# A change to a kernel

A Trainium2 kernel in raw Bass. Each change is traced through the code before it is run; then its result is given, and at the end why.

## The inputs

The reference program's inputs, by name, type and shape:

~~~text
x: float32 [3125, 160]
src: int32 [103125]
dst: int32 [103125]
edge_attr_4: float32 [103125, 4]
edge_attr_64: float32 [103125, 64]
node_vec1: float32 [3125, 1]
L0_gnn_lin1_ws: float32 [64, 64]
L0_gnn_lin1_wv: float32 [32, 32]
L0_gnn_fc_w1: float32 [64, 64]
L0_gnn_fc_w2: float32 [64, 224]
L0_gnn_sc_ws: float32 [64, 96]
L0_gnn_sc_wv: float32 [32, 32]
L0_gnn_lin2_ws: float32 [96, 96]
L0_gnn_lin2_wv: float32 [128, 32]
L1_gnn_W1: float32 [64, 64]
L1_gnn_W2: float32 [32, 64]
L1_gnn_W3: float32 [64, 32]
L1_gnn_W4: float32 [32, 32]
L1_gnn_W5: float32 [32, 32]
L1_gnn_Ws: float32 [64, 64]
L1_gnn_Wv: float32 [32, 32]
~~~

## The kernel

This version passes the check below. Parts that the changes do not touch are left out, as marked.

~~~python
import numpy as np
from contextlib import ExitStack
import concourse.bass as bass
# ... lines 4 to 9 stand in the diff
RMAX = bass.bass_isa.ReduceOp.max
P = 128
N = 3125
E = 103125
NT = -(-N // P)
NPAD = NT * P
S_CH, V_CH = 64, 32
VC = 3 * V_CH
D = S_CH + VC
W_N = 2 * S_CH + 3 * V_CH
S_OUT = 96
PRE = S_OUT + VC
TILES = 7
CHUNKS = ((0, 4), (4, 7))
GROUP = TILES * P
UNROLL = 4
GROUPS = -(-E // GROUP)
ITERS = GROUPS // UNROLL
assert GROUPS == ITERS * UNROLL
E_PAD = GROUPS * GROUP
REAL = -(-E // P) - (GROUPS - 1) * TILES
SHORT = tuple(tuple(u == UNROLL - 1 and REAL <= a for a, b in CHUNKS) for u in range(UNROLL))
TOP, LOW = (0, 1, 4, 5), (2, 3, 6)
HID = len(TOP) * P
HALVES = 2
PAIR = UNROLL // HALVES
WIN = 32
ACC_W = NPAD + WIN
EPS = 1e-5
BLOCKS = 14
MSG = BLOCKS * WIN
# ... lines 41 to 46 left out
ROWS = (S_OUT, D // 2)
PLANES_OF = (((1, 3, 4), tuple(range(PLANES[0]))), (tuple(range(PLANES[1])),) * 2)
BATCH = 5
ROOT_AT = (2, 7, 12, 17)
ROOTS = (0, 18, NT)
# ... lines 52 to 60 stand in the diff
assert LEAD == PERIOD - 1
ROW_TILES = (2, 2)
# ... lines 63 to 66 left out
RAW = TILES + CHUNKS[0][1]
RAW_SLOTS = 4
# ... lines 69 to 71 left out
def build(nc, x, node_vec, x_node, src_idx, src_rows0, src_rows1, src_by_row, node_id, dst_idx, edge_sh, edge_feat, ident, iota, lin_sc, lin_sc_scale,
          fc1, fc2, big0, big0_scale, l1_pair, l1_pair_scale, l1_out, l1_out_scale, out):
    table = [nc.dram_tensor(f"node_table_{l}", (NPAD, D), F32, kind="Internal").ap() for l in range(2)]
# ... lines 75 to 79 left out
    with ctx:
        def sb(name, shape, dt=F32):
            return ctx.enter_context(nc.sbuf_tensor(name, shape, dt))
        def ps(name, shape):
# ... lines 84 to 102 stand in the diff
        span = sb("span", [1, GROUPS])
        place = sb("place", [1, GROUPS])
        place_i = sb("place_i", [1, GROUPS], I32)
        turns_f = sb("turns_f", [1, 1])
        turns_i = sb("turns_i", [1, 3], I32)
# ... lines 108 to 110 left out
        warm = sb("warm", [P, 1])
        ident_sb = sb("ident_sb", [P, P])
# ... lines 113 to 119 stand in the diff
        raw_var = sb("raw_var", [P, RAW, 2])
        raw_k = sb("raw_k", [P, RAW])
# ... lines 122 to 132 left out
        shift = sb("shift", [P, NT])
        sig = sb("sig", [P, 4, S_OUT])
        val = sb("val", [P, 4, D])
        g = sb("g", [P, UNROLL * TILES + 2, D])
# ... lines 137 to 148 stand in the diff
        big0_k = prod[:, 0, :, :].rearrange("p t c -> p (t c)")[:, 0:PLANES[0] * PRE].rearrange("p (m c) -> p m c", c=PRE)
        w_ps = ps("w_ps", [P, 2, 4, 256])
        banks = w_ps[:].rearrange("p h t c -> p (h t c)").rearrange("p (b c) -> p b c", c=512)
        hid_ps = ps("hid_ps", [P, HID])
        sums = ps("sums", [P, 2, 512])
        mixed = ps("mixed", [P, 512])
# ... lines 155 to 160 stand in the diff
        x_in = [sem(f"x_in{b}") for b in range(len(batches))]
        dst_in = sem("dst_in")
# ... lines 163 to 225 left out
        h1_ready = sem("h1_ready")
        h1_by_dve = sem("h1_by_dve")
        scaled = sem("scaled")
        rows1_out = sem("rows1_out")
        added = sem("added")
        weights_ready = sem("weights_ready")
# ... lines 232 to 237 stand in the diff
        pieces = [range(*ends) for ends in PIECES]
        by_dve = [tiles for tiles in pieces if tiles[0] >= BY_ACT]
        thirds = [range(t, min(t + THIRD, NT)) for t in range(0, NT, THIRD)]
# ... lines 241 to 247 stand in the diff
            for t in tiles:
                last = nc.vector.bn_stats(stats[:, t, :], X[:, t, :])
            last.then_inc(stats_done, 1)
            dve.wait_ge(stats_done, n + 1)
            for t in tiles:
                last = nc.vector.bn_aggr(mean_var[:, t, :], stats[:, t, :])
            last.then_inc(var_done, 1)
# ... lines 255 to 526 left out
        def edge_layer(layer):
# ... lines 528 to 533 left out
            gathered = [[sem(L + f"gathered{u}{h}") for h in range(len(CHUNKS))] for u in range(UNROLL)]
            hid_done = sem(L + "hid_done")
            silu_done = sem(L + "silu_done")
            w_done = sem(L + "w_done")
            prod_done = sem(L + "prod_done")
            hot_done = sem(L + "hot_done")
            sel_done = sem(L + "sel_done")
            agg_done = sem(L + "agg_done")
            turn_done = sem(L + "turn_done")
            lin2_done = sem(L + "lin2_done")
            lin2_copied = sem(L + "lin2_copied")
            acc_done = sem(L + "acc_done")
            gather_begun = sem(L + "gather_begun")
# ... lines 547 to 575 stand in the diff
                total = eng.value_load(turns_i[0:1, 2:3], min_val=1, max_val=-(-N // WIN))
                return eng.Fori(0, total)
            def pass_over(eng, r):
                end = eng.snap(GROUPS * r + GROUPS)
                eng.wait_ge(acc_done, end)
                eng.sem_inc(pass_left, 1)
# ... lines 582 to 602 left out
            def slot(p, u, j):
                if u == UNROLL - 1 and j >= CHUNKS[1][0] and 0 <= p < ROW_TILES[layer]:
                    n = j - CHUNKS[1][0]
                    return (UNROLL * TILES - 3 + 2 * n) if p == 0 else (UNROLL * TILES - 2 + n)
                return u * TILES + j
            def by_row_at(p, u, j):
                return j == TILES - 1 and u == UNROLL - 1 and 0 <= p < ROW_TILES[layer]
# ... lines 610 to 619 left out
            def begin_rows(eng, i, f, e, again):
                if again:
                    eng.wait_ge(prod_done if own_weights else agg_done, eng.snap((2 if own_weights else 1) * UNROLL * f))
                eng.wait_ge(by_row_in[layer][i], eng.snap(16 * e + 16))
                eng.sem_inc(pass_left, 1)
            def sync(sp):
# ... lines 626 to 628 left out
                with passes(sp) as r:
                    q = sp.snap(ITERS * r)
                    sp.wait_ge((rows_out, rows1_out)[layer], 16 * (len(HEAD_PIECES), len(pieces))[layer])
                    sp.sem_inc(pass_left, 1)
# ... lines 633 to 635 left out
                    with sp.Fori(1, PERIODS) as k:
                        e = sp.snap(PERIODS * r + k)
                        for part in range(PERIOD):
                            it = sp.snap(PERIOD * k + part)
# ... lines 640 to 646 stand in the diff
                                sp.dma_start(g[:, 0:RAW, :].rearrange("p t c -> p (t c)"), first_rows).then_inc(first_landed, 16)
                                sp.wait_ge(first_landed, sp.snap(16 * r + 16))
                                sp.sem_inc(first_back, 1)
# ... lines 650 to 656 left out
                    sp.wait_ge(named_in[layer], end)
                    rows_end(sp, 0, r)
            def rows_end(eng, i, r):
                eng.wait_ge(by_row_in[layer][i], eng.snap(16 * PERIODS * r + 16 * (PERIODS + 1)))
                eng.sem_inc(pass_left, 1)
# ... lines 662 to 671 stand in the diff
                if part == PERIOD - 1:
                    load_by_row(sp, 0, k + 1)
            def more_feat(sp, f, it, h):
                if own_weights:
                    used = sp.snap(UNROLL * f + (h + 1) * PAIR)
                    sp.wait_ge(hid_done, used)
                    if isinstance(it, int):
# ... lines 679 to 687 stand in the diff
                brought = own_weights and u * TILES + CHUNKS[h][1] <= RAW
                if brought and isinstance(it, int) and it == 0:
                    eng.wait_ge(first_ready, u * TILES + CHUNKS[h][1])
                    eng.wait_ge(first_back, eng.snap(pass_of[eng] + 1))
                    return
                turns = eng.snap((ITERS - 1) * pass_of[eng] + it) if SHORT[u][h] or brought else f
                eng.wait_ge(gathered[u][h], ours * turns + (0 if brought else ours))
            def gpsimd(pool):
                def gather(f, it, u):
                    skip = max(0, min(RAW - u * TILES, TILES)) if own_weights and it == 0 else 0
                    if skip == TILES:
                        return
                    if own_weights and it == 1 and u == 0:
                        pool.wait_ge(first_out, 16)
                    if it:
                        used = pool.snap((2 if own_weights else 1) * (UNROLL * f + (u + 1 - UNROLL)))
# ... lines 704 to 719 stand in the diff
                    pool.sem_inc(gather_begun, 1)
                    for it in range(ITERS):
                        f = pool.snap(q + it)
                        for u in range(UNROLL):
                            gather(f, it, u)
                    if own_weights:
                        for h, (a, b) in enumerate(RAW_SETS):
                            pool.wait_ge(raw_in[h], 16 * (b - a))
                        nc.gpsimd.tensor_tensor(pool_sb[:, 1:2], pool_sb[:, 0:1], pool_sb[:, 0:1], ALU.add).then_inc(pool_set, 1)
                        pool.wait_ge(pool_set, pool.snap(r + 2))
                        pool.sem_inc(pool_seen, 1)
                    pass_over(pool, r)
            def scalar(act):
                def silu(f, o, s):
                    act.wait_ge(hid_done, UNROLL * f + (o + 1))
                    if s is None or s >= 2:
                        act.wait_ge(w_done, 2 * UNROLL * f + (2 * o - 2))
                    nc.scalar.activation(hid[:, o % 2, :], hid_ps[:], ACT.Silu,
                                         scale=float(S_CH) ** -0.5).then_inc(silu_done, 1)
# ... lines 739 to 753 stand in the diff
                    part = (p + 1) % PERIOD
                    tile = e if part else e + 1
                    n = part * UNROLL + o
                    shares = SHARES[layer]
# ... lines 758 to 763 left out
                def stage(f, it, o, s, p, e, k):
                    if own_weights:
                        if s == GROUPS - 1:
# ... lines 767 to 781 stand in the diff
                        if s is None or s + 1 < GROUPS:
# ... lines 783 to 788 stand in the diff
                with passes(act) as r:
                    stages(act, r, stage, GROUPS + 2)
                    if ROW_TILES[layer] == 2:
                        rows_end(act, 1, r)
            def vector(dve):
                def select(f, it, o, s):
                    if s is None or s >= 2:
                        dve.wait_ge(agg_done, UNROLL * f + (o - 1))
# ... lines 797 to 800 left out
                    nc.vector.tensor_tensor(hot[:, 0:n, :], steps.unsqueeze(1).to_broadcast([P, n, WIN]),
                                            rel[:, at].unsqueeze(2).to_broadcast([P, n, WIN]),
                                            ALU.is_equal).then_inc(hot_done, 1)
                    dve.wait_ge(hot_done, UNROLL * f + (o + 1))
                    nc.vector.tensor_tensor(sel[:, o % 2, 0:n, :].rearrange("p t (k n) -> p t k n", k=4),
# ... lines 806 to 831 stand in the diff
                    b = min(b, tiles_of(s))
                    n = b - a
                    w = w_ps[:, h, 0:n, :]
                    at = [slot(p, u, j) for j in range(a, b)]
# ... lines 836 to 857 left out
                def turn(f, o, s):
                    dve.wait_ge(agg_done, UNROLL * f + (o + 1))
                    if o % UNROLL == 0 and s != 0:
                        dve.wait_ge(lin2_done, f)
                    nc.vector.transpose(turned_all[:, o % UNROLL, 0:planes, :].rearrange("p c n -> p (c n)"),
                                        sums[:, o % 2, 0:width]).then_inc(turn_done, 1)
                def accumulate(f, it, some, end):
                    at = it if end else it - 1
                    bases = [dve.value_load(place_i[0:1, bass.ds(UNROLL * at + o, 1)], min_val=0, max_val=NPAD) for o in some]
                    for o, base in zip(some, bases):
# ... lines 868 to 872 left out
                        nc.vector.tensor_tensor(to, to, lin_out[:, :, o * WIN:(o + 1) * WIN], ALU.add).then_inc(acc_done, 1)
                def stage(f, it, o, s, p, e, k):
                    if s == 0:
                        dve.wait_ge(node_id_in, 16)
                        if own_weights:
                            dve.wait_ge(named_in[layer], 16 * f + 16)
# ... lines 879 to 889 stand in the diff
                            products(f, it, o, 0, s, p, e)
                            if tiles_of(s) == TILES:
                                products(f, it, o, 1, s, p, e)
                            if o == UNROLL - 1 and s != GROUPS - 1:
                                if s == GROUPS - 1 - UNROLL:
                                    dve.wait_ge(named_in[layer], 16 * f + 32)
# ... lines 896 to 904 stand in the diff
                    if o >= UNROLL:
                        if o == UNROLL + 1:
                            accumulate(f, it, range(UNROLL), 1)
                    elif o >= 2 and (s is None or UNROLL <= s < GROUPS - 2):
# ... lines 909 to 915 left out
            def tensor(pe):
# ... lines 917 to 924 left out
                def edge_weights(f, o, h, s):
                    if h == 0:
                        pe.wait_ge(silu_done, UNROLL * f + (o + 1))
                    if s is None or s >= 1:
                        pe.wait_ge(prod_done, 2 * UNROLL * f + (2 * o + h - 1))
                    a, b = CHUNKS[h]
                    for j in range(2):
                        for part, k in ((TOP, 0), (LOW, 1)):
                            if 2 * h + j < len(part) and part[2 * h + j] < tiles_of(s):
                                at = slice(k * S_CH, (k + 1) * S_CH)
                                last = nc.tensor.matmul(w_ps[:, h, part[2 * h + j] - a, 0:W_N],
                                                        hid[at, o % 2, (2 * h + j) * P:(2 * h + j + 1) * P], fc2_sb[at, :],
                                                        tile_position=(k * S_CH, 0), start=True, stop=True)
                    last.then_inc(w_done, 1 if tiles_of(s) == TILES else 2)
                def aggregate(f, it, o, s, p, e):
                    n = tiles_of(s)
# ... lines 941 to 947 stand in the diff
                    for j in range(n):
                        if not own_weights and j in (a for a, b in CHUNKS):
# ... lines 950 to 957 stand in the diff
                        if own_weights:
                            for k in range(4):
                                c, step = PLANE_AT[k]
                                at = slice(k * WIN, (k + 1) * WIN)
                                row = prod[:, o % 2, j, c * WIN:c * WIN + step * width]
                                row = row.rearrange("p (m s n) -> p m s n", s=step, n=WIN)[:, :, 0, :]
                                last = nc.tensor.matmul(sums[at, o % 2, 0:width].rearrange("p (m n) -> p m n", n=WIN),
                                                        sel[:, o % 2, j, at], row,
                                                        tile_position=(0, k * WIN), **first_last)
                        else:
# ... lines 968 to 979 stand in the diff
                    pe.wait_ge(turn_done, UNROLL * f + UNROLL * end)
                    for r in range(2):
                        of = PLANES_OF[layer][r]
                        for m in of:
                            last = nc.tensor.matmul(lin_ps[:, r, :].rearrange("p (u n) -> p u n", n=WIN),
                                                    big[:, m, r * rows_of:(r + 1) * rows_of], turned_all[:, :, m, :],
                                                    start=(m == of[0]), stop=(m == of[-1]))
                    last.then_inc(lin2_done, 1)
                def stage(f, it, o, s, p, e, k):
# ... lines 989 to 1000 stand in the diff
                        if s == 0:
                            hidden(f, 0, 0)
                        if s is None or s < GROUPS:
# ... lines 1004 to 1023 left out
        def tensor_mid(pe):
# ... lines 1025 to 1033 left out
            for m in range(PLANES[1]):
# ... lines 1035 to 1039 left out
                last.then_inc(comp_done, 1)
            pe.wait_ge(comp_copied, PLANES[1])
        def scalar_mid(act):
# ... lines 1043 to 1049 left out
            for t in range(NT):
                gate(t)
            root(act, parts[0], 0, var1_step, root1_done)
            act.wait_ge(norm1_ready, 1)
# ... lines 1054 to 1059 stand in the diff
                nc.scalar.activation(big1_sb[:, m, :], banks[:, m % BANKS, 0:D], ACT.Copy).then_inc(comp_copied, 1)
        def vector_mid(dve):
            n = 0
            for t in range(NT + 2):
# ... lines 1064 to 1078 left out
                if u >= 0:
                    dve.wait_ge(x_ready, u + 1)
                    last = nc.vector.bn_stats(stats[:, u, :], X[:, u, :])
                    if u == parts[n][-1]:
# ... lines 1083 to 1086 left out
                        last.then_inc(var1_step, 1)
                        n += 1
            n = 0
            for i, own in enumerate(by_dve):
# ... lines 1091 to 1094 left out
                for u in own:
                    last = nc.vector.tensor_scalar(H[:, u, :], X[:, u, :], rstd[:, u:u + 1], shift[:, u:u + 1], ALU.mult, ALU.add)
                last.then_inc(scaled, 1)
                dve.wait_ge(scaled, i + 1)
                at = slice(own[0], own[-1] + 1)
                nc.vector.tensor_scalar(H[:, at, :], H[:, at, :], 0.0, None, ALU.max).then_inc(h1_by_dve, 1)
            assert n == len(parts)
            dve.wait_ge(h1_by_dve, len(by_dve))
# ... lines 1103 to 1119 stand in the diff
                    sp.wait_ge(h1_ready, tiles[-1] + 1)
                else:
                    sp.wait_ge(h1_by_dve, by_dve.index(tiles) + 1)
                sp.dma_start(table_v[1][:, at, :], H[:, at, :]).then_inc(rows1_out, 16)
        def tensor_tail(pe):
            for b, tiles in enumerate(thirds):
                if b >= BANKS:
                    pe.wait_ge(y_ready, b - BANKS + 1)
                for t in tiles:
                    for r in range(2):
                        c = (t - tiles[0]) * D + r * ROWS[1]
                        last = nc.tensor.transpose(banks[:, b % BANKS, c:c + ROWS[1]], acc[1][:, r, t * P:(t + 1) * P],
                                                   ident_sb[0:ROWS[1], 0:ROWS[1]])
                last.then_inc(node1_done, 1)
# ... lines 1134 to 1192 left out
    def put(k, at, half, to, weights):
        full[k, at[half], :, to] = weights
# ... lines 1195 to 1198 left out
        a, b, own = (i + 1) % 3, (i + 2) % 3, slice(S_OUT + i, PRE, 3)
# ... lines 1200 to 1252 left out
def kernel(x, src, dst, edge_attr_4, edge_attr_64, node_vec1, L0_gnn_lin1_ws, L0_gnn_lin1_wv, L0_gnn_fc_w1,
# ... lines 1254 to 1262 left out
    e_src, e_dst, e_sh = pad(src, E_PAD), pad(dst, E_PAD, "edge"), pad(edge_attr_4, E_PAD)
    by_tile = pad(edge_attr_64, E_PAD).reshape(GROUPS, TILES, P, S_CH).transpose(0, 3, 1, 2)
    feat = np.zeros((GROUPS, 2, S_CH, len(TOP), P), np.float32)
    feat[:, 0] = by_tile[:, :, TOP]
    feat[:, 1, :, 0:len(LOW)] = by_tile[:, :, LOW]
    feat = feat.reshape(GROUPS // PAIR, PAIR, P, HID).transpose(0, 2, 1, 3).reshape(GROUPS // PAIR, P, PAIR * HID)
# ... lines 1269 to 1278 left out
    k_v = 64.0 ** -0.5 * 16.0 ** -0.5 * 128.0 ** -0.5
    ks = np.concatenate([_ones(k_s, 64, 96), _ones(k_s * 3.0 ** -0.5, 32, 96)])
# ... lines 1281 to 1288 stand in the diff
        "x": pad(x, NPAD),
# ... lines 1290 to 1297 stand in the diff
        "edge_sh": by_edge(e_sh),
        "edge_feat": np.ascontiguousarray(feat),
        "ident": np.eye(P, dtype=np.float32),
        "iota": np.tile(np.arange(WIN, dtype=np.float32), (P, 1)),
# ... lines 1302 to 1320 left out
~~~

## The check

Each version is built for the chip and then run in the instruction-level simulator with its race detector on. The run must end, and the outputs must be finite and agree with the reference within bounds. A version can fail by a data race, a semaphore race, a deadlock, NaN or inf, wrong values, a read of memory that it has not written, or a refusal by the build. The simulator fills memory that was never written with NaN and refuses most reads of bytes that still belong to an earlier tile.

## Change 1, to the kernel above

~~~diff
--- before.py
+++ after.py
@@ -4,6 +4,7 @@
 from concourse import mybir
 F32 = mybir.dt.float32
 I32 = mybir.dt.int32
+F32R = mybir.dt.float32r
 ALU = mybir.AluOpType
 ACT = mybir.ActivationFunctionType
 AXX = mybir.AxisListType.X
@@ -52,9 +53,14 @@
 BY_ACT = 12
 PIECES = ((0, 2), (BY_ACT, 15), (2, 5), (15, 18), (5, 8), (18, 22), (8, BY_ACT), (22, NT))
 THIRD = 3
-PICKED = ((2,), (0, 2))
-MORE_AT = ((), (0,1,2))
-PICK_ROWS = ((2,), (0, 1, 2))
+PICKED0 = 2
+PICKS = ((0, 6), (1, 5), (1, 6), (2, 6), (3, 5))
+MATCH_OF = (0, 1, 2, 0, 1)
+BANK_OF = (0, 1, 2, 3, 1)
+NP = len(PICKS)
+EARLY = 4
+LAST_OF = [max((k for k in range(i) if MATCH_OF[k] == MATCH_OF[i]), default=max(k for k in range(NP) if MATCH_OF[k] == MATCH_OF[i]) - NP) - i for i in range(NP)]
+PICK_ROWS = (1, NP)
 PERIOD = 3
 LEAD = ITERS % PERIOD
 PERIODS = ITERS // PERIOD
@@ -84,19 +90,29 @@
             return ctx.enter_context(nc.psum_tensor(name, shape, F32))
         def sem(name):
             return ctx.enter_context(nc.semaphore(name))
-        acc0_all = sb("acc0", [P, 2, ACC_W])
+        arena_at = -(-nc.sbuf_base // 32) * 32
+        ARENA = 2 * HID + 2 * TILES * MSG + HALVES * PAIR * HID + 2 * ACC_W
+        arena = sb("arena", [P, ARENA])
+        def arena_part(a, n):
+            assert a + n <= ARENA
+            return arena[:, a:a + n]
+        AT_FEAT = 2 * HID + 2 * TILES * MSG
+        AT_ACC0 = AT_FEAT + HALVES * PAIR * HID
+        work = arena_part(0, AT_FEAT)
+        feat = arena_part(AT_FEAT, HALVES * PAIR * HID).rearrange("p (h c) -> p h c", h=HALVES)
+        acc0_all = arena_part(AT_ACC0, 2 * ACC_W).rearrange("p (r n) -> p r n", r=2)
         acc0 = acc0_all[0:ROWS[0], :, :]
         acc1 = sb("acc1", [P, 2, ACC_W])
         acc = (acc0, acc1[0:ROWS[1], :, :])
         hT = acc1[:, :, 0:NPAD]
         X = sb("X", [P, NT, D])
+        H_at = -(-nc.sbuf_base // 32) * 32
         H = sb("H", [P, NT, D])
         a_col = sb("a_col", [P, NT])
         src = sb("src", [P, GROUPS * TILES], I32)
         dst = sb("dst", [P, GROUPS * TILES], I32)
         rel = sb("rel", [P, GROUPS * TILES])
         sh = sb("sh", [P, GROUPS * TILES, 4])
-        feat = sb("feat", [P, HALVES, PAIR * HID])
         first = sb("first", [P, GROUPS])
         least = sb("least", [P, 2, GROUPS])
         both = sb("both", [P, 2, GROUPS])
@@ -113,7 +129,7 @@
         iota_sb = sb("iota_sb", [P, WIN])
         node_id_sb = sb("node_id_sb", [P, NT])
         by_row = [sb(f"by_row{i}", [1, P], I32) for i in range(2)]
-        named = sb("named", [P, max(map(len, PICK_ROWS)), P], I32)
+        named = sb("named", [P, max(PICK_ROWS), P], I32)
         lin = sb("lin", [P, S_ALL + V_ALL])
         lin_k = sb("lin_k", [P, S_ALL + V_ALL])
         raw_stats = sb("raw_stats", [P, RAW, 6])
@@ -137,12 +153,15 @@
         sel = sb("sel", [P, 2, TILES, 4 * WIN])
         turned_all = sb("turned", [P, UNROLL, PLANES[0], WIN])
         lin_sb = sb("lin_sb", [S_OUT, 2, UNROLL * WIN])
-        work = sb("work", [P, 2 * HID + 2 * TILES * MSG])
         hid = work[:, 0:2 * HID].rearrange("p (b c) -> p b c", b=2)
         prod = work[:, 2 * HID:].rearrange("p (b t c) -> p b t c", b=2, t=TILES)
         by_tile = lambda row: row.rearrange("p (t e) -> p t e", e=P)
-        match = ((by_tile(acc1[:, 1, 0:NPAD]),),
-                 (by_tile(work[:, 0:NPAD]), by_tile(work[:, NPAD:2 * NPAD]), by_tile(acc0_all[:, 0, 0:NPAD])))
+        match0 = by_tile(acc1[:, 1, 0:NPAD])
+        SPLIT = NT * 2 * D
+        assert SPLIT + 2 * NPAD <= ARENA and NPAD <= NT * D
+        split = nc.alloc_sbuf_tensor_at("split", [P, NT, 2 * D], F32R, offset=arena_at)
+        match = [nc.alloc_sbuf_tensor_at(f"match{b}", [P, NT, P], F32R, offset=at)
+                 for b, at in enumerate((arena_at + 4 * SPLIT, arena_at + 4 * (SPLIT + NPAD), H_at))]
         raw = prod[:, 1, :, :].rearrange("p t c -> p (t c)")[:, 0:RAW * (D + 1)].rearrange("p (t c) -> p t c", c=D + 1)
         rawT = work[:, 0:2 * HID].rearrange("p (s c n) -> p s c n", c=2, n=P)
         blank = prod[:, 0, :, :].rearrange("p t c -> p (t c)")[:, 0:HID]
@@ -155,6 +174,10 @@
         hot = mixed[:, 0:TILES * WIN].rearrange("p (t n) -> p t n", n=WIN)
         steps = mixed[:, TILES * WIN:(TILES + 1) * WIN]
         wanted = mixed[:, 512 - P:512]
+        early_named = hid_ps[:, 0:EARLY * P].rearrange("p (i e) -> p i e", e=P)
+        late_named = arena_part(SPLIT + 2 * NPAD, P)
+        wanted_of = [early_named[:, i, :] for i in range(EARLY)] + [late_named]
+        assert len(wanted_of) == NP and EARLY * P <= HID
         BANKS = 4
         CHUNK_N = [slice(c, min(c + 512, NPAD)) for c in range(0, NPAD, 512)]
         batches = [range(b, b + BATCH) for b in range(0, NT, BATCH)]
@@ -232,6 +255,9 @@
         comp_done = sem("comp_done")
         comp_copied = sem("comp_copied")
         node1_done = sem("node1_done")
+        feat_idle = sem("feat_idle")
+        upper_ready = sem("upper_ready")
+        split_ready = sem("split_ready")
         y_ready = sem("y_ready")
         y_out = sem("y_out")
         parts = [range(a, b) for a, b in zip(ROOTS, ROOTS[1:])]
@@ -241,7 +267,7 @@
         def load_feat(sp, chunk, h):
             sp.dma_start(feat[:, h, :], edge_feat[bass.ds(chunk, 1), :, :].rearrange("a p c -> (a p) c")).then_inc(feat_in[h], 16)
         def load_named(sp, layer, it):
-            n = len(PICK_ROWS[layer])
+            n = PICK_ROWS[layer]
             sp.dma_start(named[:, 0:n, :].rearrange("p u e -> p (u e)"),
                          (src_rows0, src_rows1)[layer][bass.ds(it, 1), :].to_broadcast([P, n * P])).then_inc(named_in[layer], 16)
         def spread(dve, tiles, n, stats_done, var_done):
@@ -547,29 +573,22 @@
             pass_left = sem(L + "pass_left")
             named_read = sem(L + "named_read")
             row_landed = [sem(L + f"row_landed{i}") for i in range(2)]
+            named_cast = sem(L + "named_cast")
+            late_cast = sem(L + "late_cast")
             match_done = sem(L + "match_done")
             found = sem(L + "found")
             found_copied = sem(L + "found_copied")
             pass_of = {}
-            more_at, pick_rows = MORE_AT[layer], PICK_ROWS[layer]
-            def picks_of(p):
-                return pick_rows if p in more_at else PICKED[layer]
-            def picks_before(f, p, e):
-                n = len(more_at)
-                return len(PICKED[layer]) * f + (n * e + (n if p < 0 else sum(m < p for m in more_at)) if n else 0)
-            def pick_number(f, p, e, i, nxt=0):
-                if nxt:
-                    f, p, e = f + 1, (p + 1 if p != PERIOD - 1 else 0), (e + 1 if p in (-1, PERIOD - 1) else e)
-                return picks_before(f, p, e) + i
-            def pick_after(o, s, p, ahead):
+            def picks_at(o, s, ahead):
                 u, nxt = (o + ahead) % UNROLL, (o + ahead) // UNROLL
-                then = picks_of((p + 1) % PERIOD if nxt and p >= -1 else p)
-                if not own_weights and u in then and (s is None or s + ahead < GROUPS):
-                    return then.index(u), nxt
-                return None
-            def fetched(p, s, u):
-                return u in picks_of(p) and not (own_weights and s is not None and not UNROLL <= s < GROUPS - UNROLL)
-            found_at = sums[:, 0:1, 256:512] if own_weights else banks
+                if s is not None and s + ahead >= GROUPS:
+                    return []
+                return [(i, nxt) for i in range(NP) if PICKS[i][0] == u]
+            def exists(i, s):
+                return s is None or s < GROUPS and PICKS[i][1] < tiles_of(s)
+            def fetched(s):
+                return s is None or UNROLL <= s < GROUPS - UNROLL
+            found_at = sums[:, 0, 256:256 + D]
             def tiles_of(s):
                 return REAL if s == GROUPS - 1 else TILES
             def passes(eng):
@@ -640,7 +659,7 @@
                             sync_turn(sp, sp.snap(q + it), it, part, e, k)
                     for it in range(PERIOD * PERIODS, ITERS):
                         f = sp.snap(q + it)
-                        more_rows(sp, f, it, it - (ITERS - PERIOD), sp.snap(PERIODS * r + (PERIODS - 1)))
+                        more_rows(sp, f, it)
                         if it == ITERS - 1:
                             if own_weights:
                                 sp.wait_ge(prod_done, sp.snap(2 * UNROLL * f + 3))
@@ -662,10 +681,13 @@
             def sync_turn(sp, f, it, part, e, k):
                 a, b = sum(PARTS[:part]), sum(PARTS[:part + 1])
                 some = a + (b - a) // 4
+                if not own_weights:
+                    more_rows(sp, f, it)
                 if part == 0:
                     begin_rows(sp, 0, f, e, not isinstance(k, int))
                 fetch_rows(sp, mybir.EngineType.SP, 0, a, some)
-                more_rows(sp, f, it, part - LEAD if isinstance(k, int) else (part - LEAD) % PERIOD, e if part == PERIOD - 1 else e - 1)
+                if own_weights:
+                    more_rows(sp, f, it)
                 more_feat(sp, f, it, 0)
                 fetch_rows(sp, mybir.EngineType.SP, 0, some, b)
                 more_feat(sp, f, it, 1)
@@ -679,9 +701,8 @@
                         load_feat(sp, (HALVES * it + HALVES + h) % (HALVES * ITERS), h)
                     else:
                         load_feat(sp, sp.snap(HALVES * it + (HALVES + h)), h)
-            def more_rows(sp, f, it, p, e):
-                used = sp.snap(pick_number(f, p, e, 0, 1))
-                sp.wait_ge(named_read, used)
+            def more_rows(sp, f, it):
+                sp.wait_ge(named_read, sp.snap(f + 1))
                 load_named(sp, layer, (it + 1) % ITERS if isinstance(it, int) else sp.snap(it + 1))
             def wait_gathered(eng, f, it, u, h):
                 ours = 16 * (CHUNKS[h][1] - CHUNKS[h][0])
@@ -704,16 +725,21 @@
                         pool.wait_ge(prod_done if own_weights else agg_done, used)
                         pool.sem_inc(gather_begun, 1)
                     p = (it - LEAD) % PERIOD if it >= LEAD else -1
-                    tiles = min(tiles_of(UNROLL * it + u), TILES - fetched(p, UNROLL * it + u, u) - by_row_at(p, u, TILES - 1))
-                    ends = [min(b, tiles) for a, b in CHUNKS]
-                    for j in range(skip, tiles):
-                        h = 0 if j < CHUNKS[0][1] else 1
-                        missing = CHUNKS[h][1] - ends[h] if j == ends[h] - 1 else 0
-                        at = TILES * (UNROLL * it + u) + j
-                        nc.gpsimd.indirect_dma_start(
-                            out=g[:, slot(p, u, j), :], out_offset=None, in_=table[layer],
-                            in_offset=bass.IndirectOffsetOnAxis(ap=src[:, at:at + 1], axis=0),
-                        ).then_inc(gathered[u][h], 16 + 16 * missing)
+                    group = UNROLL * it + u
+                    n = tiles_of(group)
+                    others = {TILES - 1} if by_row_at(p, u, TILES - 1) else set()
+                    if own_weights:
+                        others |= {TILES - 1} if u == PICKED0 and fetched(group) else set()
+                    else:
+                        others |= {j for v, j in PICKS if v == u}
+                    for h, (a, b) in enumerate(CHUNKS):
+                        own = [j for j in range(max(a, skip), min(b, n)) if j not in others]
+                        for j in own:
+                            missing = b - max(a, skip) - len(own) if j == own[-1] else 0
+                            nc.gpsimd.indirect_dma_start(
+                                out=g[:, slot(p, u, j), :], out_offset=None, in_=table[layer],
+                                in_offset=bass.IndirectOffsetOnAxis(ap=src[:, TILES * group + j:TILES * group + j + 1], axis=0),
+                            ).then_inc(gathered[u][h], 16 + 16 * missing)
                 with passes(pool) as r:
                     q = pool.snap(ITERS * r)
                     pool.wait_ge((rows_out, rows1_out)[layer], 16 * (len(HEAD_PIECES), len(pieces))[layer])
@@ -739,15 +765,23 @@
                 def copy(f, end):
                     act.wait_ge(lin2_done, f + end)
                     nc.scalar.activation(lin_out, lin_ps, ACT.Copy).then_inc(lin2_copied, 1)
-                def put(f, p, e, u, i, nxt, first):
-                    act.wait_ge(found, pick_number(f, p, e, i, nxt) + 1)
+                def put(f, first):
+                    act.wait_ge(found, f + 1)
                     if not first:
-                        free = UNROLL * nxt + u + 1 - UNROLL
-                        if own_weights:
-                            act.wait_ge(prod_done, 2 * UNROLL * f + 2 * free)
-                        else:
-                            act.wait_ge(agg_done, UNROLL * f + free)
-                    nc.scalar.activation(g[:, slot(-1, u, TILES - 1), :], found_at[:, i, 0:D], ACT.Copy).then_inc(found_copied, 1)
+                        act.wait_ge(prod_done, 2 * UNROLL * f + 2 * (PICKED0 + 1 - UNROLL))
+                    nc.scalar.activation(g[:, slot(-1, PICKED0, TILES - 1), :], found_at, ACT.Copy).then_inc(found_copied, 1)
+                def cast_early(f, nxt):
+                    act.wait_ge(named_in[layer], 16 * f + (16 * nxt + 16))
+                    if nxt:
+                        act.wait_ge(match_done, NP * f + EARLY)
+                    nc.scalar.activation(early_named, named[:, 0:EARLY, :], ACT.Copy).then_inc(named_cast, 1)
+                def cast_late(f, nxt):
+                    if nxt:
+                        act.wait_ge(match_done, NP * f + NP)
+                    nc.scalar.activation(late_named, named[:, EARLY, :], ACT.Copy).then_inc(late_cast, 1)
+                    act.wait_ge(named_cast, f + (nxt + 1))
+                    act.wait_ge(late_cast, f + (nxt + 1))
+                    act.sem_inc(named_read, 1)
                 def row_part(f, it, o, s, p, e, k):
                     if ROW_TILES[layer] < 2 or o >= UNROLL or p < -1 or (p == PERIOD - 1 and s is not None):
                         return
@@ -767,15 +801,14 @@
                             nc.scalar.activation(acc[1][:, 1, :], zero[0:ROWS[1], :].to_broadcast([ROWS[1], ACC_W]),
                                                  ACT.Copy).then_inc(acc1_clear, 1)
                         if o == 1:
-                            if fetched(p, s, 2):
-                                put(f, p, e, 2, 0, 0, s == 1)
+                            if fetched(s):
+                                put(f, s == 1)
                             else:
                                 act.sem_inc(found_copied, 1)
                     else:
                         if s == 0:
-                            put(f, p, e, 0, 0, 0, True)
-                        if pick_after(o, s, p, 1):
-                            put(f, p, e, (o + 1) % UNROLL, *pick_after(o, s, p, 1), s is not None and s + 1 < UNROLL)
+                            cast_early(f, 0)
+                            cast_late(f, 0)
                     if own_weights:
                         if s == 0:
                             silu(f, 0, 0)
@@ -783,6 +816,11 @@
                             silu(f, o + 1, None if s is None else s + 1)
                     if o % UNROLL == own_weights and (s is None or s >= UNROLL):
                         copy(f, 1 if o >= UNROLL else 0)
+                    if not own_weights and (s is None or s < GROUPS - UNROLL):
+                        if o == 0:
+                            cast_early(f, 1)
+                        if o == 2:
+                            cast_late(f, 1)
                     row_part(f, it, o, s, p, e, k)
                 if ROW_TILES[layer] == 2:
                     load_by_row(act, 1, 0)
@@ -806,26 +844,44 @@
                                             hot[:, 0:n, :].unsqueeze(2).to_broadcast([P, n, 4, WIN]),
                                             sh[:, at, :].unsqueeze(3).to_broadcast([P, n, 4, WIN]),
                                             ALU.mult).then_inc(sel_done, 1)
-                def compare(f, p, e, u, i, nxt, fresh):
-                    m = pick_number(f, p, e, i, nxt)
-                    if i == 0:
-                        dve.wait_ge(named_in[layer], 16 * f + (16 * nxt + 16))
-                    if i or not fresh:
-                        dve.wait_ge(match_done, m)
-                    nc.vector.tensor_copy(wanted, named[:, pick_rows.index(u), :]).then_inc(named_read, 1)
-                    dve.wait_ge(named_read, m + 1)
-                    if not fresh:
-                        dve.wait_ge(found, m if own_weights else m - 1)
+                def match_rows(f):
+                    dve.wait_ge(named_in[layer], 16 * f + 32)
+                    dve.wait_ge(match_done, f + 1)
+                    nc.vector.tensor_copy(wanted, named[:, 0, :]).then_inc(named_read, 1)
+                    dve.wait_ge(named_read, f + 2)
+                    dve.wait_ge(found, f + 1)
                     wide = [P, NT, P]
-                    nc.vector.tensor_tensor(match[layer][i], wanted.unsqueeze(1).to_broadcast(wide),
+                    nc.vector.tensor_tensor(match0, wanted.unsqueeze(1).to_broadcast(wide),
                                             node_id_sb[:].unsqueeze(2).to_broadcast(wide),
                                             ALU.is_equal).then_inc(match_done, 1)
+                def compare(f, i, nxt, s):
+                    if not exists(i, s):
+                        dve.wait_ge(match_done, NP * f + (NP * nxt + i))
+                        dve.sem_inc(match_done, 1)
+                        return
+                    dve.wait_ge(named_cast if i < EARLY else late_cast, f + (nxt + 1))
+                    n = NP * nxt + i + LAST_OF[i] + 1
+                    if not (s is not None and s < UNROLL and n <= 0):
+                        dve.wait_ge(found, NP * f + n)
+                    wide = [P, NT, P]
+                    nc.vector.tensor_tensor(match[MATCH_OF[i]][:], wanted_of[i].unsqueeze(1).to_broadcast(wide),
+                                            node_id_sb[:].unsqueeze(2).to_broadcast(wide),
+                                            ALU.is_equal).then_inc(match_done, 1)
+                def join(f, p, i, nxt, s):
+                    if not exists(i, s):
+                        dve.wait_ge(found_copied, NP * f + (NP * nxt + i))
+                        dve.sem_inc(found_copied, 1)
+                        return
+                    u, j = PICKS[i]
+                    dve.wait_ge(found, NP * f + (NP * nxt + i + 1))
+                    nc.vector.tensor_reduce(g[:, slot(p, u, j), :], banks[:, BANK_OF[i], 0:2 * D].rearrange("p (h c) -> p c h", h=2),
+                                            AXX, ALU.add).then_inc(found_copied, 1)
                 def products(f, it, o, h, s, p, e):
                     u = o % UNROLL
                     dve.wait_ge(w_done, 2 * UNROLL * f + (2 * o + h + 1))
                     wait_gathered(dve, f, it, u, h)
-                    if h and fetched(p, s, u):
-                        dve.wait_ge(found_copied, pick_number(f, p, e, picks_of(p).index(u)) + 1)
+                    if h and u == PICKED0 and fetched(s):
+                        dve.wait_ge(found_copied, f + 1)
                     elif h and by_row_at(p, u, TILES - 1):
                         dve.wait_ge(row_landed[p], 16 * P * e + 16 * P)
                     a, b = CHUNKS[h]
@@ -879,11 +935,24 @@
                             dve.sem_inc(named_read, 1)
                             dve.sem_inc(match_done, 1)
                         else:
-                            compare(f, p, e, PICKED[layer][0], 0, 0, True)
-                    if s is None or s < GROUPS:
+                            for u in range(2):
+                                for i, nxt in picks_at(0, s, u):
+                                    compare(f, i, nxt, s + u)
+                    live = s is None or s < GROUPS
+                    before = None if s is None else s - 1
+                    if live:
                         select(f, it, o, s)
-                        if pick_after(o, s, p, 2):
-                            compare(f, p, e, (o + 2) % UNROLL, *pick_after(o, s, p, 2), s is not None and s + 2 < UNROLL)
+                    if not own_weights:
+                        if s is None or 1 <= s <= GROUPS:
+                            turn(f, o - 1, before)
+                        if s == 0:
+                            for i, nxt in picks_at(o, s, 0):
+                                join(f, p, i, nxt, s)
+                        for i, nxt in picks_at(o, s, 2) if live else []:
+                            compare(f, i, nxt, None if s is None else s + 2)
+                        for i, nxt in picks_at(o, s, 1) if live else []:
+                            join(f, p, i, nxt, None if s is None else s + 1)
+                    if live:
                         if s == GROUPS - 2:
                             accumulate(f, it, range(UNROLL), 0)
                         if own_weights:
@@ -896,9 +965,9 @@
                                     dve.sem_inc(named_read, 1)
                                     dve.sem_inc(match_done, 1)
                                 else:
-                                    compare(f, p, e, 2, 0, 1, False)
-                    if s is None or 1 <= s <= GROUPS:
-                        turn(f, o - 1, None if s is None else s - 1)
+                                    match_rows(f)
+                    if own_weights and (s is None or 1 <= s <= GROUPS):
+                        turn(f, o - 1, before)
                     if s == GROUPS:
                         nc.vector.tensor_scalar(rel[:], rel[:], float(WIN), None, ALU.subtract)
                         nc.vector.tensor_scalar(place[:], place[:], float(WIN), float(NPAD), ALU.add, ALU.min)
@@ -941,7 +1010,7 @@
                     pe.wait_ge(sel_done, UNROLL * f + (o + 1))
                     if s is None or s >= 2:
                         pe.wait_ge(turn_done, UNROLL * f + (o - 1))
-                    if own_weights and o == 0 and fetched(p, s, 2):
+                    if own_weights and o == 0 and fetched(s):
                         pe.wait_ge(found_copied, f + 1)
                     if o % UNROLL == 1 and (s is None or s >= UNROLL):
                         pe.wait_ge(lin2_copied, f)
@@ -950,8 +1019,8 @@
                             wait_gathered(pe, f, it, o, 1 if j else 0)
                         if not own_weights and by_row_at(p, o % UNROLL, j):
                             pe.wait_ge(row_landed[p], 16 * P * e + 16 * P)
-                        if not own_weights and j == TILES - 1 and fetched(p, s, o % UNROLL):
-                            pe.wait_ge(found_copied, pick_number(f, p, e, picks_of(p).index(o % UNROLL)) + 1)
+                        if not own_weights and (o % UNROLL, j) in PICKS:
+                            pe.wait_ge(found_copied, NP * f + (PICKS.index((o % UNROLL, j)) + 1))
                         if own_weights and j in (a for a, b in CHUNKS):
                             pe.wait_ge(prod_done, 2 * UNROLL * f + (2 * o + (1 if j else 0) + 1))
                         first_last = dict(start=(j == 0), stop=(j == n - 1))
@@ -968,12 +1037,21 @@
                             last = nc.tensor.matmul(sums[:, o % 2, 0:D], sel[:, o % 2, j, :],
                                                     g[:, slot(p, o % UNROLL, j), :], **first_last)
                     last.then_inc(agg_done, 1)
-                def find(f, p, e, i, nxt, first=False):
-                    if own_weights and not first:
+                def find0(f, first):
+                    if not first:
                         pe.wait_ge(turn_done, UNROLL * f - 1)
-                    pe.wait_ge(match_done, pick_number(f, p, e, i, nxt) + 1)
+                    pe.wait_ge(match_done, f + 1)
                     for t in range(NT):
-                        last = nc.tensor.matmul(found_at[:, i, 0:D], match[layer][i][:, t, :], H[:, t, :],
+                        last = nc.tensor.matmul(found_at, match0[:, t, :], H[:, t, :], start=(t == 0), stop=(t == NT - 1))
+                    last.then_inc(found, 1)
+                def find(f, i, nxt, s):
+                    if not exists(i, s):
+                        pe.wait_ge(found, NP * f + (NP * nxt + i))
+                        pe.sem_inc(found, 1)
+                        return
+                    pe.wait_ge(match_done, NP * f + (NP * nxt + i + 1))
+                    for t in range(NT):
+                        last = nc.tensor.matmul(banks[:, BANK_OF[i], 0:2 * D], match[MATCH_OF[i]][:, t, :], split[:, t, :],
                                                 start=(t == 0), stop=(t == NT - 1))
                     last.then_inc(found, 1)
                 def lin2(f, end):
@@ -989,12 +1067,14 @@
                     before = None if s is None else s - 1
                     if not own_weights:
                         if s == 0:
-                            find(f, p, e, 0, 0)
-                        if pick_after(o, s, p, 1):
-                            find(f, p, e, *pick_after(o, s, p, 1))
+                            pe.wait_ge(split_ready, 1)
+                            for i, nxt in picks_at(o, s, 0):
+                                find(f, i, nxt, s)
+                        for i, nxt in picks_at(o, s, 1) if s is None or s < GROUPS else []:
+                            find(f, i, nxt, None if s is None else s + 1)
                     elif o == 1:
-                        if fetched(p, s, 2):
-                            find(f, p, e, 0, 0, s == 1)
+                        if fetched(s):
+                            find0(f, s == 1)
                         else:
                             pe.sem_inc(found, 1)
                     if own_weights:
@@ -1054,6 +1134,11 @@
             root(act, parts[1], 1, var1_step, root1_done)
             for u in range(BY_ACT):
                 normalise(u, h1_ready)
+            act.wait_ge(feat_idle, 1)
+            act.wait_ge(h1_ready, BY_ACT)
+            nc.scalar.activation(split[:, 0:BY_ACT, 0:D], H[:, 0:BY_ACT, :], ACT.Copy).then_inc(upper_ready, 1)
+            act.wait_ge(h1_by_dve, len(by_dve))
+            nc.scalar.activation(split[:, BY_ACT:, 0:D], H[:, BY_ACT:, :], ACT.Copy).then_inc(upper_ready, 1)
             nc.scalar.activation(acc[1][:, 0, :], zero[0:ROWS[1], :].to_broadcast([ROWS[1], ACC_W]), ACT.Copy).then_inc(acc1_clear, 1)
             for m in range(PLANES[1]):
                 act.wait_ge(comp_done, m + 1)
@@ -1103,17 +1188,24 @@
             nc.vector.tensor_tensor(X[:, BY_ACT:, :], X[:, BY_ACT:, :], H[:, BY_ACT:, :], ALU.add).then_inc(added, 1)
             dve.wait_ge(h1_ready, BY_ACT)
             nc.vector.tensor_tensor(X[:, 0:BY_ACT, :], X[:, 0:BY_ACT, :], H[:, 0:BY_ACT, :], ALU.add).then_inc(added, 1)
+            for h, at in enumerate((slice(0, BY_ACT), slice(BY_ACT, NT))):
+                dve.wait_ge(upper_ready, h + 1)
+                last = nc.vector.tensor_tensor(split[:, at, D:2 * D], H[:, at, :], split[:, at, 0:D].bitcast(F32), ALU.subtract)
+            last.then_inc(split_ready, 1)
             then = Steps(dve, edge_set)
             windows(then)
             dve.wait_ge(pair_in, 64)
             nc.vector.tensor_tensor(pair[:], pair[:], pair_k[:], ALU.mult)
             nc.vector.tensor_tensor(wout[:], wout[:], wout_k[:], ALU.mult).then_inc(weights_ready, 1)
             dve.wait_ge(acc1_clear, 2)
+            dve.wait_ge(split_ready, 1)
+            dve.wait_ge(rows1_out, 16 * len(pieces))
         def gpsimd_mid(pool):
             for t in range(NT):
                 pool.wait_ge(val_ready, t + 1)
                 nc.gpsimd.tensor_tensor(X[:, t, :], X[:, t, :], val[:, t % BANKS, :], ALU.add).then_inc(x_ready, 1)
         def sync_mid(sp):
+            sp.sem_inc(feat_idle, 1)
             for tiles in pieces:
                 at = slice(tiles[0], tiles[-1] + 1)
                 if tiles[0] < BY_ACT:
@@ -1281,8 +1373,8 @@
     kv = np.concatenate([_ones(k_v, 96, 32), _ones(k_v * 2.0 ** -0.5, 32, 32)])
     c0, c1 = (S_CH + V_CH) ** -0.5, (3.0 / (S_CH + 2 * V_CH)) ** 0.5
     inv3, inv6 = 3.0 ** -0.5, 6.0 ** -0.5
-    by_turn = e_src.reshape(ITERS, UNROLL, TILES, P)[:, :, TILES - 1, :]
-    picked_rows = lambda layer: np.ascontiguousarray(by_turn[:, PICK_ROWS[layer], :].reshape(ITERS, -1))
+    by_turn = e_src.reshape(ITERS, UNROLL, TILES, P)
+    picked_rows = lambda picks: np.ascontiguousarray(np.concatenate([by_turn[:, u, j] for u, j in picks], 1))
     by_turn_last = e_src.reshape(ITERS, UNROLL, TILES, P)[:, UNROLL - 1, TILES - 1, :]
     by_row = np.concatenate([by_turn_last[[LEAD + i + PERIOD * (k % PERIODS) for k in range(PERIODS + 1)]] for i in range(2)])
     arrays = {
@@ -1290,8 +1382,8 @@
         "node_vec": np.ascontiguousarray(pad(node_vec1, NPAD).reshape(NT, P).T),
         "x_node": np.concatenate([pad(x, NPAD), pad(node_vec1, NPAD)], 1),
         "src_idx": by_edge(e_src),
-        "src_rows0": picked_rows(0),
-        "src_rows1": picked_rows(1),
+        "src_rows0": picked_rows([(PICKED0, TILES - 1)]),
+        "src_rows1": picked_rows(PICKS),
         "src_by_row": np.ascontiguousarray(by_row),
         "node_id": np.arange(NPAD, dtype=np.float32).reshape(NT, P).T.copy(),
         "dst_idx": by_edge(e_dst),
~~~

### Trace

**Step 1: inventory.**
- Constants: adds `F32R`, `PICKS`, `MATCH_OF`, `BANK_OF`, `NP`=5, `EARLY`=4 and `LAST_OF`. `PICK_ROWS` becomes (1, 5).
- Memory: one `arena` holds `work`, `feat` and `acc0`. `split` and `match[0..1]` are laid over it at byte offsets, `match[2]` over `H`. `early_named` lies in `hid_ps`, `late_named` in the arena.
- Semaphores: `feat_idle`, `upper_ready`, `split_ready`, `named_cast`, `late_cast`.
- `picks_at`, `exists` and `fetched` replace the period-dependent pick counting.
- SP: `more_rows` is simpler and comes first in layer 1. Pool: gathers skip picked tiles.
- ACT: `put` for layer 0, casts for layer 1. DVE: `match_rows`, `compare`, `join`, with `turn` moved earlier in layer 1. PE: `find0`, `find`.
- Mid phase: `split` is built and `rows1_out` awaited. Host: index rows.

**Step 2: arena sizes.** `NT`=25, `NPAD`=3200, `D`=160, `HID`=512, `MSG`=448. `work` is 0..7296, `feat` 7296..9344, `acc0` 9344..15808. `split` takes 0..8000, `match[0]` 8000..11200, `match[1]` 11200..14400, `late_named` 14400..14528. Both asserts hold: 14400 ≤ 15808 and 3200 ≤ 4000. Byte offsets 32000 and 44800 are multiples of 32. `named` grows by at most 1 KiB per partition; the full SBUF total cannot be formed.

**Step 3: who still uses the overlaid bytes?** `hid`, `prod` and `feat` serve `own_weights`, which is layer 0. ACT writes `split` after `act.wait_ge(feat_idle, 1)`, which SP posts at the start of `sync_mid`. Whether SP has waited for the last wrapped `load_feat` lies in left-out lines before `sp.wait_ge(named_in[layer], end)`. PE reads of `prod` precede the node values, and these precede `h1_ready`. The `acc0` bytes are overwritten only in layer 1, after `split_ready`, hence after the second ACT copy and `h1_by_dve`. `match[2]` destroys `H`: the DVE additions come before the subtraction that raises `split_ready`, which DVE itself awaits with `dve.wait_ge(split_ready, 1)`, ACT's copies are closed by `upper_ready`, and the table DMAs by `dve.wait_ge(rows1_out, 16 * len(pieces))`. Layer 1's `find` now reads `split`. Tail lines are partly unseen.

**Step 4: is `split` complete and legal?** ACT writes columns 0..159 for tiles 0..11, then 12..24. DVE writes 160..319 after `upper_ready` 1 and 2. PE waits `split_ready` before its first layer-1 find. All three writers and readers use all 128 partitions. The halves are the rounded value and its remainder, both declared `F32R`; `match` is 0 or 1. Both matmul operands are `F32R`, and 320 fp32 output columns fit one 2 KiB bank. The Trainium skill gives no `F32R` precision; subtracting the stored upper half recovers what rounding lost, up to a second rounding.

**Step 5: does ACT's new wait in the middle hang?** It waits for `h1_by_dve` 4; the DVE pieces from tile 12 on are four. Those come before DVE's `upper_ready` waits. `weights_ready` follows on DVE, and ACT's `comp_done` waits follow its copies. No printed edge goes back.

**Step 6: PSUM use.** `w_ps` takes 4 banks, `hid_ps` 1, `sums` 2, `mixed` 1: eight. The PSUM page of the Trainium skill says two engines must be kept apart by bank and quadrant. `hid_ps`: ACT's `cast_early(f,1)` waits `match_done` 5f+4, so picks 0..3 of f have been compared; DVE's next early compare waits `named_cast` f+2. Pick 4 reads SBUF, so it cannot meet that write. Every compare has at most one PSUM input, and `tensor_reduce` has only one input.

**Step 7: order of picks.** At s=0 DVE compares 0,1,2, joins 0, compares 3, joins 1,2. Stage 1: compare 4, join 3. Stage 2: compare 0', join 4. Stage 3: compare 1',2', join 0'. PE finds 0,1,2; then 3; then 4; then 0'. All three counters rise in pick order, as the waits require.

**Step 8: match buffer reuse.** `LAST_OF` is (-2,-2,-5,-3,-3). Pick 3 waits `found` 5f+1, pick 4 waits 5f+2. Pick 0' waits 5f+4, pick 1' 5f+5, pick 2' 5f+3. Each is the previous user of that buffer. First-trip values for 0,1,2 are -1, 0, -2, so the wait is skipped only there.

**Step 9: does pick 4 overwrite bank 1 before pick 1 is joined?** `find` waits only for `match_done`. But join 1 is issued at stage 0 and compare 4 at stage 1, both on DVE, whose queue the skill calls strict FIFO. `match_done` from compare 4 therefore follows join 1's read. Pick 1' is compared at stage 3, after join 4 at stage 2. Banks 0, 2, 3 also join before their next compare.

**Step 10: cyclic waits.** `turn(o-1)` now precedes joins. Its aggregate needs joins made two stages earlier, and PE's finds for o+1 need compares made at DVE stage o-1. Compare 0' at stage 2 needs find 3, which PE reaches at stage 1; compare 1' at stage 3 needs find 4 at PE stage 2. ACT stage 0 waits for compare 3, stage 2 for compare 4, both earlier or same-stage DVE work not waiting on those casts. No cycle appears.

**Step 11: `named`.** `cast_late` bumps `named_read` after both cast semaphores, giving f+1 at s=0 and f+2 in iteration f. SP's load for f+1 waits f+1, so both casts of f have finished reading. ACT needs `named_in` 16f+32 at stage 0. A middle iteration keeps the offsets; the last one has no casts and totals `ITERS` per pass.

**Step 12: `g` slots and gathers.** u=0: chunk 1 gathers 4,5, missing 1. u=1: only 4, missing 2, adding 48. u=3 with a row tile: others {5,6}, also 48. For layer 0, it=0, u=1: `skip`=4, first chunk empty, second complete. Last group has `REAL`=1: chunk 0 adds 64; chunk 1 is `SHORT`. Join of (3,5) uses slot 26 or 27. Slot 27 may have held j=6 of the prior iteration, but stage 0's turn waits agg 4f before stage 2's join. Pool's write back to 27 waits agg 4f too.

**Step 13: tail group.** Pick 4 has 5 < 1 false, so compare, find and join each wait for their own previous count and bump it. `picks_at` returns nothing beyond group 115. Layer 0's `match_rows`, `put` and `find0` reproduce the old counts f+1 and f+2.

**Step 14: forecast.** No printed line gives a fault. The riskiest access is the `match[2]` write over `H`, closed by the `rows1_out` and `split_ready` waits together with `upper_ready`. Remaining doubt rests on left-out lines: the last feature load, possible aliases of `work` in the middle phase, and late readers of `H`. The version is expected to pass.

Verdict before the run: it passes the check (chance of passing: 73 in 100).

### Result

The version passed the check.

## Why change 1 passed

A near version failed with a data race:

~~~text
PsumBankConflict: PSUM bank conflict (core 0): DVE READ(hid_ps) and the earlier Activation WRITE(hid_ps) both use PSUM bank 4, partitions 0-31, and nothing orders them: the earlier instruction is Activation instruction #1470 and engine DVE is only synchronized with Activation instructions through #1469.
Prior Instruction I-12188 : ACT Activation out=[dt.float32@hid_ps_set+384:[[512, 128], [1, 128]]] in=[dt.int32@named_set+384:[[640, 128], [1, 128]], 0, 1, 0] func=ActivationFunctionType.Copy 
[cut]
~~~

From that version to this one (the hunks that bear on the fault; 6 others are left out):

~~~diff
--- before.py
+++ after.py
@@ -59,5 +59,5 @@
 BANK_OF = (0, 1, 2, 3, 1)
 NP = len(PICKS)
-EARLY = 3
+EARLY = 4
 LAST_OF = [max((k for k in range(i) if MATCH_OF[k] == MATCH_OF[i]), default=max(k for k in range(NP) if MATCH_OF[k] == MATCH_OF[i]) - NP) - i for i in range(NP)]
 PICK_ROWS = (1, NP)
@@ -176,7 +176,7 @@
         wanted = mixed[:, 512 - P:512]
         early_named = hid_ps[:, 0:EARLY * P].rearrange("p (i e) -> p i e", e=P)
-        late_named = (hid_ps[:, EARLY * P:HID], wanted)
-        wanted_of = [early_named[:, i, :] for i in range(EARLY)] + list(late_named)
-        assert len(wanted_of) == NP and (EARLY + 1) * P == HID
+        late_named = arena_part(SPLIT + 2 * NPAD, P)
+        wanted_of = [early_named[:, i, :] for i in range(EARLY)] + [late_named]
+        assert len(wanted_of) == NP and EARLY * P <= HID
         BANKS = 4
         CHUNK_N = [slice(c, min(c + 512, NPAD)) for c in range(0, NPAD, 512)]
@@ -776,6 +779,5 @@
                     if nxt:
                         act.wait_ge(match_done, NP * f + NP)
-                    nc.scalar.activation(late_named[0], named[:, EARLY, :], ACT.Copy)
-                    nc.scalar.activation(late_named[1], named[:, EARLY + 1, :], ACT.Copy).then_inc(late_cast, 1)
+                    nc.scalar.activation(late_named, named[:, EARLY, :], ACT.Copy).then_inc(late_cast, 1)
                     act.wait_ge(named_cast, f + (nxt + 1))
                     act.wait_ge(late_cast, f + (nxt + 1))
~~~

The most delicate spot is PSUM bank 4, `hid_ps`: in layer 1 ACT writes the cast row indices there and DVE compares read them. The PSUM page sets the rule: two engines must not touch one bank and quadrant at once, even in different columns.

In the near version `EARLY = 3`, and `late_named` began with `hid_ps[:, EARLY * P:HID]`. Of the two cast semaphores, early compares wait only for `named_cast`, yet the late cast still wrote the same bank afterwards. The message shows that write, `hid_ps_set+384` from `named_set+384` (index 3), as Activation #1470, with DVE synchronized only through #1469. Likely #1469 is the adjacent `cast_early(f, 0)` at s=0 and the DVE read is an early compare; the message does not name the read.

Here `EARLY = 4`, so one activation fills all 512 columns before `named_cast` rises. `late_named = arena_part(SPLIT + 2 * NPAD, P)` puts the fifth pick in SBUF, so the late cast leaves PSUM alone. The next overwrite is held by `act.wait_ge(match_done, NP * f + EARLY)`: picks 0 to 3 have been compared. Pick 4 reads the arena, and the next early compare waits for `named_cast` f+2. Chip behaviour was not run; the pass settles nothing there.

The trace in hindsight. Step 6 decided it: it followed the `hid_ps` write and read from both sides and noted that "Pick 4 reads SBUF".

Step 3 goes beyond the printed lines in "overwritten only in layer 1, after `split_ready`". `late_named` occupies 14400..14528, inside `acc0` (9344..15808), and ACT writes it at s=0; the printed waits ahead of it include `named_in` in `cast_early` and, earlier in the middle phase, `feat_idle`, `h1_ready`, `h1_by_dve` and `comp_done`. ACT has no printed `split_ready` wait; `comp_done` would imply it if PE first waits for `weights_ready`, which DVE posts after `split_ready`, but that PE line is left out.

Recounted and right: offsets, `LAST_OF`, the 48 and 64 increments, slots 26 and 27. Step 3's claims on the last feature load and on PE reads of `prod` rested on left-out lines, as did the cross-pass order. For the simulated run the result settles those doubts, the late readers of `H`, and the unformed space total.

To carry over. When one engine fills a PSUM bank for another in two writes, check that a reader released by the first write is also ordered with the second, even where their columns differ; here the cure was one write for the whole bank, with the late part in SBUF.
